# A change to a kernel

A Trainium2 kernel in raw Bass. Each change is traced through the code before it is run; then its result is given, and at the end why.

## The inputs

From the reference program:

~~~python
kernel_name = 'mk_adj_resnorm_d4_adj_r2_f98e9a'
~~~

The reference program's inputs, by name, type and shape:

~~~text
x: float32 [8192, 128]
adj: int32 [8192, 8192]
L0_gnn_attn: float32 [256, 1]
L1_gnn_W: float32 [128, 128]
L1_gnn_a: float32 [256]
L2_gnn_W: float32 [4, 128, 32]
L2_gnn_a: float32 [4, 64, 1]
L3_gnn_W: float32 [128, 128]
L3_gnn_a: float32 [256, 1]
~~~

## The kernel

This version passes the check below. Parts that the changes do not touch are left out, as marked.

~~~python
import concourse.bass as bass
from concourse import mybir
from contextlib import ExitStack
f32 = mybir.dt.float32
bf16 = mybir.dt.bfloat16
i32 = mybir.dt.int32
ALU = mybir.AluOpType
ACT = mybir.ActivationFunctionType
AX = mybir.AxisListType
N = 8192
D = 128
T = N // D
KEY, QRY = D, D + 4
WX = D + 8
EPS = 1e-5
LAYERS = [(1, 0.2, -1e9), (1, 0.2, -1e9), (4, 0.2, -9e15), (1, 0.01, -9e16)]
SLOTS = 16
PACK = 8
WORDS = N // PACK
SEGS = 8
SEG = WORDS // SEGS
HALF = N // 2
SHIFT = (2 ** PACK - 1) * (WORDS // 2)
PROFILE = [(1, 16), (1, 8), (2, 7), (4, 6), (5, 5), (6, 4), (6, 3), (5, 2), (2, 1)]
ROOM = [s for n, s in PROFILE for _ in range(n)]
PAIRS = T // 2
assert len(ROOM) == PAIRS
BIG = 1e30
TW = D + 4
RW = D + SLOTS + 4
R_SLOT, R_Q0, R_Q1, R_ID = D, D + SLOTS, D + SLOTS + 1, D + SLOTS + 2
RX = RW + D + 1
FEW = 8
FORCE = None
GRP = 4
class Chain:
    def __init__(self, eng, sem):
        self.eng, self.sem, self.base, self.count = eng, sem, 0, 0
    def loop(self, i, per):
        self.start, self.per = self.count, per
        self.base = i * per
    def endloop(self, trips):
        assert self.count - self.start == self.per, (self.count - self.start, self.per)
        self.base, self.count = 0, self.start + self.per * trips
    def add(self, ins):
        self.count += 1
        ins.then_inc(self.sem, 1)
    def wait(self):
        self.eng.wait_ge(self.sem, self.base + self.count)
    def link(self, ins):
        self.add(ins)
        self.wait()
def build_program(nc, x, adj, L0_attn, L1_W, L1_a, L2_W, L2_a, L3_W, L3_a, out):
    ctx = ExitStack()
    with ctx:
        def sb(name, shape, dt=f32):
            return ctx.enter_context(nc.sbuf_tensor(name, shape, dt))
        def pb(name, shape, dt=f32):
            return ctx.enter_context(nc.psum_tensor(name, shape, dt))
        def sem(name):
            return ctx.enter_context(nc.semaphore(name))
# ... lines 62 to 65 left out
        WT = sb("WT", [D, 2, D])
# ... lines 67 to 74 left out
        rank_i = sb("rank_i", [D, T], i32)
# ... lines 76 to 78 left out
        class Place:
            def __init__(self, at=0):
                self.at = at
            def take(self, *shape, dt=f32):
                n = 1
                for k in shape:
# ... lines 85 to 97 left out
        X = place.take(T, D)
        AG = place.take(T, D)
        WH = place.take(T, WX)
        KB = place.take(N)
        E = place.take(N)
        A = place.take(N, dt=i32)
        PT = place.take(2, GRP * D)
# ... lines 105 to 107 left out
        TOP = 50688 - 2 * 2 * D - 2 * 2 * TW - TW
# ... lines 109 to 113 left out
        R = place.take(T, RX)
        REC = R[:, :, 0:RW]
        X0 = R[:, :, RW:RX]
        scan_end = place.at
        ADJ = [place.take(HALF, dt=i32) for _ in range(4)]
        SIGN = [place.take(HALF, dt=bf16) for _ in range(2)]
# ... lines 120 to 140 left out
        NC = SLOTS + 1
# ... lines 142 to 163 left out
        SX = R
        IDX = place.take(T, SLOTS, dt=i32)
        IDN = place.take(T, SLOTS, dt=i32)
        PEN = place.take(T, SLOTS)
        QS = place.take(T, 4)
        RID = place.take(T, dt=i32)
        RID1 = place.take(4, dt=i32)
        ISO = place.take(2)
        GW = 2 * SLOTS * TW
        G_AT = place.at
        NB = 4
        G = [place.take(GW) for _ in range(3)]
        G.append(place.take(GW // 2))
        AGP = [place.take(2, D) for _ in range(NB)]
        WT4 = [place.take(2 * SLOTS * 4) for _ in range(NB)]
        mx = [place.take(2 * 4) for _ in range(NB)]
        UE = [place.take(2, D) for _ in range(2)]
# ... lines 181 to 185 left out
        EE = place.take(2, 4 * 2 * D)
        QB = place.take(4 * D)
        place_n = place.take(2 * D)
        ends = place.take(2, 2, 3)
        assert place.at <= TOP, place.at
        XN = R[:, :, RW:RW + D]
        AGL = arena[:, G_AT:G_AT + T * D].rearrange("p (b k f) -> p b k f", k=4, f=D)
# ... lines 193 to 195 left out
        PK = [banks[:, 4 * 512:4 * 512 + WORDS], banks[:, 6 * 512:6 * 512 + WORDS]]
# ... lines 197 to 237 left out
        f_fconst = sem("sparse_constants_ready")
# ... lines 239 to 244 left out
        f_scat = sem("records_sorted")
# ... lines 246 to 248 left out
        f_g = [sem(f"neighbours_gathered{i}") for i in range(NB)]
        f_gfree = sem("gather_buffer_free")
# ... lines 251 to 270 left out
        f_ip = sem("isolated_probs_ready")
        f_im = sem("isolated_multiplied")
        f_agg2 = sem("layer2_sums_ready")
        f_nat = sem("layer2_scattered")
        f_natl = sem("layer2_loaded")
        f_xq = sem("layer3_rows_written")
        f_self = sem("layer3_rows_gathered")
        f_out = sem("output_rows_written")
        d_x = sem("dense_x_loaded")
        d_xs = sem("dense_x_staged")
        d_xT = sem("dense_x_transposed")
        d_xTc = sem("dense_xT_copied")
        d_pr = sem("dense_projected")
# ... lines 284 to 303 left out
        tables = [nc.dram_tensor(f"table{l}", (N + 1, TW), f32).ap() for l in range(4)]
        sorted_rec = nc.dram_tensor("records_in_order", (N + 1, RW), f32).ap()
        layer2_nat = nc.dram_tensor("layer2_by_node", (N, 2 * D), f32).ap()
        rows3 = nc.dram_tensor("layer3_rows", (N, TW), f32).ap()
        adj_units = adj.rearrange("(i t p) (h c) -> i t h p c", t=2, p=D, h=2)
        def unit(i, u):
            if type(i) is int:
                return adj_units[i, u // 2, u % 2, :, :]
            return adj_units[bass.ds(i, 1), u // 2, u % 2, :, :].rearrange("o p c -> p (o c)")
        def table1_rows(p):
            if type(p) is int:
                return tables[1][1 + 2 * p * D:1 + 2 * (p + 1) * D, :].rearrange("(t p) w -> p t w", p=D)
            rows = tables[1][1:N + 1, :].rearrange("(m t p) w -> m p t w", t=2, p=D)
            return rows[bass.ds(p, 1), :, :, :].rearrange("o p t w -> p (o t) w")
        with nc.Block() as block:
            @block.gpsimd
            def _(pool):
                nc.gpsimd.memset(ident[:], 1.0).then_inc(s_zero, 1)
                nc.gpsimd.memset(ones[:], 1.0).then_inc(s_zero, 1)
                nc.gpsimd.memset(A2[:], 0.0).then_inc(s_zero, 1)
                nc.gpsimd.memset(Wext[:], 0.0).then_inc(s_zero, 1)
                pool.wait_ge(s_zero, 4)
                nc.gpsimd.affine_select(out=ident[:], in_=ident[:], compare_op=ALU.is_equal, fill=0.0, base=0,
                                        pattern=[[-1, D]], channel_multiplier=1).then_inc(s_id, 1)
            @block.sync
            def _(sp):
# ... lines 330 to 348 left out
            def _(pe):
                pe.wait_ge(s_id, 1)
                pe.wait_ge(s_load, 17 * 16)
                nc.tensor.transpose(psA[:, 0:D], Wext[:, 1, 0:D], ident[:])
                nc.tensor.transpose(psA[:, D:2 * D], Wext[:, 2, 0:D], ident[:])
                nc.tensor.transpose(psA[:, 2 * D:3 * D], W2nat[:], ident[:]).then_inc(s_wt, 1)
                pe.wait_ge(s_wtc, 1)
                nc.tensor.matmul(psB[:, 0:2], WT[:, 0, :], A1[:], start=True, stop=True)
                nc.tensor.matmul(psB[:, 8:16], WT[:, 1, :], A2[:], start=True, stop=True)
                nc.tensor.matmul(psB[:, 16:18], W2nat[:], A3[:], start=True, stop=True).then_inc(s_wa, 1)
            @block.vector
            def _(dve):
                dve.wait_ge(s_wt, 1)
                nc.vector.tensor_copy(WT[:, :, :], psA[:, 0:2 * D].rearrange("p (k d) -> p k d", k=2)).then_inc(s_wtc, 1)
                nc.vector.tensor_copy(Wext[:, 3, 0:D], psA[:, 2 * D:3 * D])
                nc.vector.tensor_copy(Wext[:, 0, 0:D], ident[:])
                dve.wait_ge(s_wa, 1)
                nc.vector.tensor_copy(Wext[:, 1, KEY:KEY + 1], psB[:, 0:1])
                nc.vector.tensor_copy(Wext[:, 1, QRY:QRY + 1], psB[:, 1:2])
                nc.vector.tensor_copy(Wext[:, 2, KEY:KEY + 8], psB[:, 8:16])
                nc.vector.tensor_copy(Wext[:, 3, QRY:QRY + 1], psB[:, 16:17])
                nc.vector.tensor_copy(Wext[:, 3, KEY:KEY + 1], psB[:, 17:18]).then_inc(s_setup, 1)
                dve.wait_ge(s_setup, 1)
        passes = [(l, h) for l, (heads, _, _) in enumerate(LAYERS) for h in range(heads)]
        GROUPS = T // GRP
        HEADS_END = sum(heads for heads, _, _ in LAYERS[:3]) - 1
        by_head = nc.dram_tensor("sums_by_head", (4, N, D // 4), f32).ap()
        LAY_LINKS = [0, 6, 0, 1]
# ... lines 377 to 464 left out
        def dense_vector(dve):
            ch = Chain(dve, d_ch)
            n = 0
            for l, (heads, slope, neg) in enumerate(LAYERS):
                dve.wait_ge(d_wh, (l + 1) * T)
                for h in range(heads):
# ... lines 471 to 481 left out
                    with dve.Fori(0, T) as t:
# ... lines 483 to 487 left out
                        M = A[:].bitcast(f32)
# ... lines 489 to 504 left out
                with dve.Fori(0, T) as t:
# ... lines 506 to 522 left out
                    ch.link(nc.vector.reduce_sum(small[:, 7:8], E[:, 0:D], AX.X))
                    nc.vector.tensor_scalar(small[:, 8:9], small[:, 7:8], 1.0 / D, EPS, ALU.mult, ALU.add).then_inc(d_var, 1)
                    dve.wait_ge(d_rs, t + (l * T + 1))
                    ch.link(nc.vector.tensor_scalar(xt, xw, small[:, 8:9], None, ALU.mult))
                    ch.endloop(T)
                nc.vector.tensor_copy(small[:, 10:11], small[:, 8:9]).then_inc(d_lay, 1)
        STEPS = T // 2
        TURNS = T // 4
        CONSTS = NC + PACK + 6
        def wait(eng, sem, value):
            if type(value) is not int or value > 0:
                eng.wait_ge(sem, value)
        def of(m, back, pairs=PAIRS):
            return type(m) is not int or 0 <= m - back < pairs
        def tiles(m):
            return slice(2 * m, 2 * m + 2) if type(m) is int else bass.ds(m * 2, 2)
        LAG = 4
        def by_pairs(eng, body):
            for m in range(LAG + 2):
                body(m, m % 2)
            with eng.Fori(LAG // 2 + 1, TURNS) as i:
                body(i * 2, 0)
                body(i * 2 + 1, 1)
            for m in range(PAIRS, PAIRS + LAG):
                body(m, m % 2)
        def turns(eng, body):
            body(0)
            with eng.Fori(1, TURNS) as i:
                body(i)
        with nc.Block() as block:
            @block.gpsimd
            def _(pool):
                nc.gpsimd.iota(count_f, [[1, WORDS]], base=0, channel_multiplier=-(WORDS // D),
                               allow_small_or_imprecise_dtypes=True).then_inc(s_const, 1)
                nc.gpsimd.iota(first, [[WORDS, PACK]], base=1, channel_multiplier=0,
                               allow_small_or_imprecise_dtypes=True).then_inc(s_const, 1)
                nc.gpsimd.iota(cls, [[-1, NC], [0, T]], base=SLOTS, channel_multiplier=0,
                               allow_small_or_imprecise_dtypes=True).then_inc(s_const, 1)
                for c in range(NC):
                    room = 2 * D * sum(r >= SLOTS - c for r in ROOM) if c < SLOTS else N
                    nc.gpsimd.memset(roomy[:, c:c + 1], float(room)).then_inc(s_const, 1)
                nc.gpsimd.memset(strict[:], 1.0).then_inc(s_const, 1)
                nc.gpsimd.memset(wrong, 0.0).then_inc(s_const, 1)
                for b in range(PACK):
                    nc.gpsimd.memset(mask[:, b:b + 1], WORDS << b).then_inc(s_const, 1)
                nc.gpsimd.memset(less_half, -0.5).then_inc(s_const, 1)
                pool.wait_ge(s_const, CONSTS)
                nc.gpsimd.affine_select(out=strict[:], in_=strict[:], compare_op=ALU.is_gt, fill=0.0, base=0,
                                        pattern=[[1, D]], channel_multiplier=-1).then_inc(s_const, 1)
                pool.wait_ge(s_x, 16)
                nc.gpsimd.memset(X0[:, :, D:D + 1], 1.0).then_inc(s_const, 1)
                nc.gpsimd.memset(REC[:, :, R_ID + 1:RW], 0.0).then_inc(s_const, 1)
                nc.gpsimd.iota(REC[:, :, R_ID:R_ID + 1], [[D, T], [0, 1]], base=0, channel_multiplier=1,
                               allow_small_or_imprecise_dtypes=True).then_inc(s_const, 1)
                pool.wait_ge(s_const, CONSTS + 4)
                pool.wait_ge(s_tab0[0], 16 * PAIRS // 2)
                pool.wait_ge(s_tab0[1], 16 * PAIRS // 2)
                pool.wait_ge(s_row0, 16)
                def gather0(i):
                    for j in range(2):
                        pool.wait_ge(l_idx, i * 2 + (j + 1))
                        wait(pool, l_free, i * 2 + (j - 1))
                        if type(i) is not int:
                            pool.nop(nofuse=True)
                        for t in range(2):
                            for k in range(FEW):
                                pool.indirect_dma_start(G0[j][:, t, k, :], None, tables[0],
                                                        bass.IndirectOffsetOnAxis(ap=ix0[j][:, t, k:k + 1], axis=0)).then_inc(l_g[j], 16)
                turns(pool, gather0)
            @block.sync
            def _(sp):
                sp.wait_ge(s_zrow, 1)
                sp.dma_start(tables[0][0:1, :], row0[0:1, :]).then_inc(s_row0, 16)
                for p in range(PAIRS):
                    sp.wait_ge(s_pjc, p + 1)
                    sp.dma_start(tables[0][1 + 2 * p * D:1 + 2 * (p + 1) * D, :].rearrange("(t p) w -> p t w", p=D),
                                 stage[p % 2]).then_inc(s_tab0[p % 2], 16)
                def turn(m, j):
                    rows = table1_rows(m - LAG) if of(m, LAG) else None
                    for u in range(4):
                        if of(m, -1):
                            source = unit(m + 1, u)
                            sp.wait_ge(s_sign, m * 4 + (u + 1))
                            if type(m) is not int:
                                sp.nop(nofuse=True)
                            sp.wait_ge(s_adj[(u + 2) % 4], m * 16 + (16 if u < 2 else 32))
                            sp.dma_start(ADJ[u], source).then_inc(s_adj[u], 16)
                    if of(m, LAG):
# ... lines 611 to 725 left out
            def _(dve):
# ... lines 727 to 734 left out
                def carry():
                    ch.add(nc.vector.memset(small[:, 15:16], 0.0))
                def pick(m, k):
                    dve.wait_ge(s_packed, m * 4 + (2 * k + 2))
                    ch.wait()
                    carry()
                    for g in range(SEGS):
                        last = nc.vector.max(top8[:, k, 8 * g:8 * g + 8], PK[k][:, g * SEG:(g + 1) * SEG])
                    last.then_inc(s_picked, 1)
# ... lines 744 to 825 left out
                def norm0(m, j):
                    dve.wait_ge(l_rs, m + 1)
                    for t in range(2):
                        last = nc.vector.tensor_scalar(x1[j][:, t, :], x1[j][:, t, :], mv0[j][:, t, 0:1], ve0[j][:, t:t + 1],
                                                       ALU.subtract, ALU.mult)
                    last.then_inc(l_x, 1)
# ... lines 832 to 849 left out
                PER = ch.count - before
# ... lines 851 to 860 left out
                ch.link(nc.vector.tensor_tensor_scan(run.rearrange(flat), ind.rearrange(flat), ind.rearrange(flat), 0.0, ALU.add, ALU.max))
                nc.vector.reduce_sum(cnt, ind, AX.X).then_inc(s_cnt, 1)
                dve.wait_ge(s_cntm, 1)
                ch.link(nc.vector.tensor_copy(tot, psS[:, 32:32 + NC]))
# ... lines 865 to 880 left out
                ch.link(nc.vector.reduce_max(small[:, 4:5], small[:, 0:4], AX.X))
                nc.vector.tensor_scalar(bad[:, 0:1], small[:, 4:5], 0.0, 1.0 / D, ALU.is_gt, ALU.mult).then_inc(s_bad, 1)
                dve.wait_ge(s_badm, 1)
                if FORCE == "dense":
                    ch.link(nc.vector.memset(bad_i[:], 1))
                else:
                    ch.link(nc.vector.tensor_scalar(bad_i[:], psS[:, 64:65], 0.0, None, ALU.is_gt))
        def buf(n, p):
            S = ROOM[p]
            return G[n % NB][:, 0:2 * S * TW].rearrange("p (t s w) -> p t s w", t=2, w=TW)
        def wts(n, p, heads):
            S = ROOM[p]
            return WT4[n % NB][:, 0:2 * S * heads].rearrange("p (t s h) -> p t s h", t=2, h=heads)
        ORDER = [(0, PAIRS - 1), (0, 0)] + [(l, p) for l in (1, 2, 3) for p in range(PAIRS)]
        NUM = {lp: n for n, lp in enumerate(ORDER)}
        total_g = [0] * NB
        reach = {}
        for n, (l, p) in enumerate(ORDER):
            total_g[n % NB] += 2 * ROOM[p] * 16
            reach[n] = total_g[n % NB]
        def fast_gpsimd(pool):
            for t in range(T):
                pool.indirect_dma_start(sorted_rec, bass.IndirectOffsetOnAxis(ap=rank_i[:, t:t + 1], axis=0),
                                        REC[:, t, :], None).then_inc(f_scat, 16)
            def gather(l, p):
                n = NUM[l, p]
                if n >= NB:
                    pool.wait_ge(f_gfree, n - NB + 1)
                dst = buf(n, p)
                for t in range(2):
                    for k in range(ROOM[p]):
                        pool.indirect_dma_start(dst[:, t, k, :], None, tables[l],
                                                bass.IndirectOffsetOnAxis(ap=(IDX if l == 2 else IDN)[:, 2 * p + t, k:k + 1], axis=0)).then_inc(f_g[n % NB], 16)
            nc.gpsimd.iota(place_n, [[1, 2 * D]], base=N - 2 * D + 1, channel_multiplier=0,
                           allow_small_or_imprecise_dtypes=True).then_inc(f_fconst, 1)
            for e, at in enumerate((N - 2 * D + 1, 1)):
                nc.gpsimd.iota(ends[:, e, :, :], [[D, 2], [0, 3]], base=at, channel_multiplier=1,
                               allow_small_or_imprecise_dtypes=True).then_inc(f_fconst, 1)
            pool.wait_ge(f_idx, 1)
            for e, p in enumerate((PAIRS - 1, 0)):
                for t in range(2 * p, 2 * p + 2):
                    pool.indirect_dma_start(SX[:, t, 0:D], None, x,
                                            bass.IndirectOffsetOnAxis(ap=RID[:, t:t + 1], axis=0)).then_inc(f_x0, 16)
                gather(0, p)
            pool.wait_ge(f_rank, 16)
            for e in range(2):
                pool.wait_ge(f_pc, e + 1)
                for t in range(2):
                    pool.indirect_dma_start(tables[1], bass.IndirectOffsetOnAxis(ap=RID1[:, 2 * e + t:2 * e + t + 1], axis=0),
                                            stage[e][:, t, :], None).then_inc(f_fix[e], 16)
            for l in (1, 2):
                if l == 1:
                    pool.wait_ge(f_fix[0], 32)
                    pool.wait_ge(f_fix[1], 32)
                else:
                    pool.wait_ge(f_tab[0], 16 * PAIRS // 2)
                    pool.wait_ge(f_tab[1], 16 * PAIRS // 2)
                pool.wait_ge(f_tab0, 16 * l)
                for p in range(PAIRS):
                    gather(l, p)
            for p in range(PAIRS):
                pool.wait_ge(f_agg2, p + 1)
                for t in range(2 * p, 2 * p + 2):
                    pool.indirect_dma_start(layer2_nat, bass.IndirectOffsetOnAxis(ap=RID[:, t:t + 1], axis=0),
                                            SX[:, t, 0:2 * D], None).then_inc(f_nat, 16)
            pool.wait_ge(f_xq, 16 * (PAIRS + 1))
            for t in range(T):
                pool.indirect_dma_start(SX[:, t, 0:TW], None, rows3,
                                        bass.IndirectOffsetOnAxis(ap=RID[:, t:t + 1], axis=0)).then_inc(f_self, 16)
            pool.wait_ge(f_tab[0], 16 * 2 * PAIRS // 2)
            pool.wait_ge(f_tab[1], 16 * 2 * PAIRS // 2)
            pool.wait_ge(f_tab0, 16 * 3)
            for p in range(PAIRS):
                gather(3, p)
                if p >= 4:
                    store(pool, p - 4)
            for p in range(PAIRS - 4, PAIRS):
                store(pool, p)
            pool.wait_ge(f_out, 16 * T)
        def store(pool, p):
            pool.wait_ge(f_x, NUM[3, p] + 1)
            for t in range(2 * p, 2 * p + 2):
                pool.indirect_dma_start(out, bass.IndirectOffsetOnAxis(ap=RID[:, t:t + 1], axis=0),
                                        SX[:, t, 0:D], None).then_inc(f_out, 16)
        def table_rows(l, p):
            return tables[l][1 + 2 * p * D:1 + 2 * (p + 1) * D, :].rearrange("(t p) w -> p t w", p=D)
        def fast_sync(sp):
            with nc.allow_non_contiguous_dma(reason="one column"):
                sp.dma_start(tables[1][1:N + 1, KEY + 1:KEY + 2].rearrange("(t p) w -> p t w", p=D),
                             rank1[:].unsqueeze(2)).then_inc(f_rank, 16)
            sp.wait_ge(f_scat, 16 * T)
            sp.dma_start(SX[:, :, 0:RW], sorted_rec[1:N + 1, :].rearrange("(t p) w -> p t w", p=D)).then_inc(f_rec, 16)
            sp.wait_ge(f_row0, 1)
            sp.dma_start(tables[1][0:1, :], row0[0:1, :]).then_inc(f_tab0, 16)
            for l in (2, 3):
                if l == 3:
# ... lines 977 to 980 left out
                for p in range(PAIRS):
                    sp.wait_ge(f_pc, NUM[l - 1, p] + 1)
                    sp.dma_start(table_rows(l, p), stage[p % 2]).then_inc(f_tab[p % 2], 16)
                    if l == 3:
                        sp.dma_start(rows3[2 * p * D:2 * (p + 1) * D, 0:D].rearrange("(t p) w -> p t w", p=D),
                                     XN[:, 2 * p:2 * p + 2, :]).then_inc(f_xq, 16)
                sp.wait_ge(f_row0, l)
                sp.dma_start(tables[l][0:1, :], row0[0:1, :]).then_inc(f_tab0, 16)
                if l == 3:
                    sp.dma_start(rows3[:, D:TW].rearrange("(t p) w -> p t w", p=D), QS).then_inc(f_xq, 16)
        def fast_scalar(act):
            def iso(c):
                act.wait_ge(f_ie, c + 1)
                if c >= 2:
                    act.wait_ge(f_im, c - 1)
                nc.scalar.activation(EE[:, c % 2, :], EE[:, c % 2, :], ACT.Exp).then_inc(f_ip, 1)
            def exp_w(l, p):
                n = NUM[l, p]
                act.wait_ge(f_e, n + 1)
                w = WT4[n % NB][:, 0:2 * ROOM[p] * LAYERS[l][0]]
                nc.scalar.activation(w, w, ACT.Exp).then_inc(f_w, 1)
            def elu(p):
                act.wait_ge(f_t, p + 1)
                nc.scalar.activation(UE[p % 2], UE[p % 2], ACT.Exp).then_inc(f_u, 1)
            def rstd(m):
                act.wait_ge(f_var, m + 1)
                nc.scalar.activation(lnv[m % NB], ve[m % NB], ACT.Ln).then_inc(f_ln, 1)
                act.wait_ge(f_ln, m + 1)
                nc.scalar.activation(ve[m % NB], lnv[m % NB], ACT.Exp, scale=-0.5).then_inc(f_rs, 1)
            def project(l, p):
                n = NUM[l - 1, p]
# ... lines 1012 to 1021 left out
                if l == 1:
                    act.wait_ge(f_fconst, 3)
                    nc.scalar.copy(stage[n][:, :, D + 1:TW], ends[:, n, :, :])
                    nc.scalar.copy(stage[n][:, :, 0:D + 1], prj[:, :, 0:D + 1]).then_inc(f_pc, 1)
                else:
                    nc.scalar.copy(stage[n % 2], prj[:, :, 0:TW]).then_inc(f_pc, 1)
            def mean(l):
                act.wait_ge(f_mn, (l - 1) * PAIRS)
                act.wait_ge(f_tab0, 16 * (l - 1))
                nc.scalar.activation(row0[0:1, :], acc[0:1, 0:TW], ACT.Copy, scale=1.0 / N).then_inc(f_row0, 1)
            for c in range(T // 4):
                iso(c)
# ... lines 1034 to 1040 left out
            act.wait_ge(f_cs, 2)
            nc.scalar.activation(row0[0:1, :], acc[0:1, 0:TW], ACT.Copy, scale=1.0 / N).then_inc(f_row0, 1)
            for l in (1, 2, 3):
                for q in range(PAIRS + 4):
# ... lines 1045 to 1070 left out
            def iso(c):
                pe.wait_ge(f_ip, c + 1)
                for j in range(4 * c, 4 * c + 4):
                    for t in range(2):
                        e = EE[:, c % 2, (j % 4) * 2 * D + t * D:(j % 4) * 2 * D + (t + 1) * D]
                        last = nc.tensor.matmul(psD[t][:, 0:D + 1], e, X0[:, j, :], start=(j == 0), stop=(j == T - 1))
                last.then_inc(f_im, 1)
# ... lines 1078 to 1095 left out
            def average(l, p):
                n = NUM[l - 1, p]
                pe.wait_ge(f_pc, n + 1)
                if p == 0:
                    pe.wait_ge(f_row0, l - 1)
                for t in range(2):
                    last = nc.tensor.matmul(acc[0:1, 0:TW], ones[:, 0:1], stage[n % 2][:, t, :],
                                            start=(p == 0 and t == 0), stop=(p == PAIRS - 1 and t == 1))
                last.then_inc(f_mn, 1)
            for c in range(T // 4):
                iso(c)
            def sum_pair(p):
                for t in range(2 * p, 2 * p + 2):
                    last = nc.tensor.matmul(acc[:, 300:301], SX[:, t, 0:D], ones[:, 0:1], start=(t == 2), stop=(t == 1))
                return last
# ... lines 1111 to 1122 left out
        def fast_vector(dve):
            ch = Chain(dve, f_ch)
            dve.wait_ge(f_fconst, 3)
            for t in range(T):
                if t >= 8:
                    dve.wait_ge(f_ohm, t - 7)
                nc.vector.tensor_scalar(EE[:, t // 4 % 2, t % 4 * 2 * D:(t % 4 + 1) * 2 * D], place_n, rank1[:, t:t + 1],
                                        qrys0[:, t:t + 1], ALU.is_equal, ALU.mult).then_inc(f_oh, 1)
            nc.vector.reduce_max(small[:, 0:1], keys0[:], AX.X).then_inc(f_kd, 1)
            dve.wait_ge(f_km, 1)
            nc.vector.reduce_max(small[0:1, 1:2], psB[0:1, 0:D], AX.X).then_inc(f_kd, 1)
            dve.wait_ge(f_km, 2)
            slope, neg = LAYERS[0][1], LAYERS[0][2]
# ... lines 1136 to 1138 left out
            MB = QB[:, 2 * D:4 * D]
# ... lines 1140 to 1142 left out
            def iso(c):
                if c >= 2:
                    dve.wait_ge(f_im, c - 1)
                e = EE[:, c % 2, :]
                e3 = e.rearrange("p (j i) -> p j i", j=4)
                ch.link(nc.vector.tensor_tensor(e3, QB[:, 0:2 * D].unsqueeze(1).broadcast_to([D, 4, 2 * D]),
                                                keys0[:, 4 * c:4 * c + 4].unsqueeze(2).broadcast_to([D, 4, 2 * D]), ALU.add))
                ch.link(nc.vector.scalar_tensor_tensor(out=e, in0=e, scalar=slope, in1=e, op0=ALU.mult, op1=ALU.max))
                nc.vector.scalar_tensor_tensor(out=e3, in0=e3, scalar=neg, in1=QB[:, 2 * D:4 * D].unsqueeze(1).broadcast_to([D, 4, 2 * D]),
                                               op0=ALU.add, op1=ALU.subtract).then_inc(f_ie, 1)
            for c in range(T // 4):
                iso(c)
# ... lines 1155 to 1167 left out
            ch.link(nc.vector.tensor_copy(QS[:, T - 2:T, 0], SX[:, T - 2:T, R_Q0]))
            ch.link(nc.vector.tensor_scalar(ISO, SX[:, T - 2:T, R_SLOT], 0.0, None, ALU.is_equal))
            nc.vector.tensor_copy(small[:, 11:12], small[:, 2:3]).then_inc(f_idx, 1)
            nc.vector.tensor_copy(small[:, 12:13], small[:, 2:3]).then_inc(f_idx, 1)
            def score(l, p):
                heads, slope, _ = LAYERS[l]
                n, S = NUM[l, p], ROOM[p]
                dve.wait_ge(f_g[n % NB], reach[n])
                g, w = buf(n, p), wts(n, p, heads)
                m = mx[n % NB][:, 0:2 * heads].rearrange("p (t h) -> p t h", t=2)
                for t in range(2):
                    q = QS[:, 2 * p + t, 0:heads] if l < 3 else SX[:, 2 * p + t, D:D + 1]
                    last = nc.vector.tensor_tensor(w[:, t, :, :], g[:, t, :, D:D + heads],
                                                   q.unsqueeze(1).broadcast_to([D, S, heads]), ALU.add)
                ch.link(last)
                flat = WT4[n % NB][:, 0:2 * S * heads]
                ch.link(nc.vector.scalar_tensor_tensor(out=flat, in0=flat, scalar=slope, in1=flat, op0=ALU.mult, op1=ALU.max))
                if S > 1:
                    for t in range(2):
                        last = nc.vector.tensor_tensor(w[:, t, :, :], w[:, t, :, :],
                                                       PEN[:, 2 * p + t, 0:S].unsqueeze(2).broadcast_to([D, S, heads]), ALU.add)
                    ch.link(last)
                ch.link(nc.vector.tensor_reduce(m, w.rearrange("p t s h -> p t h s"), AX.X, ALU.max))
                for t in range(2):
                    last = nc.vector.tensor_tensor(w[:, t, :, :], w[:, t, :, :],
                                                   m[:, t, :].unsqueeze(1).broadcast_to([D, S, heads]), ALU.subtract)
                last.then_inc(f_e, 1)
            def weigh(l, p):
                heads = LAYERS[l][0]
                n, S = NUM[l, p], ROOM[p]
                dve.wait_ge(f_w, n + 1)
                g, w = buf(n, p), wts(n, p, heads)
                m = mx[n % NB][:, 0:2 * heads].rearrange("p (t h) -> p t h", t=2)
                ch.link(nc.vector.tensor_reduce(m, w.rearrange("p t s h -> p t h s"), AX.X, ALU.add))
                ch.link(nc.vector.reciprocal(m, m))
                for t in range(2):
                    last = nc.vector.tensor_tensor(w[:, t, :, :], w[:, t, :, :],
                                                   m[:, t, :].unsqueeze(1).broadcast_to([D, S, heads]), ALU.mult)
                ch.link(last)
                if l == 1:
                    nc.vector.tensor_copy(IDX[:, 2 * p:2 * p + 2, 0:S], g[:, :, :, D + 1])
                for t in range(2):
                    v = g[:, t, :, 0:D].rearrange("p s (h d) -> p s h d", h=heads)
                    last = nc.vector.tensor_tensor(v, v, w[:, t, :, :].unsqueeze(3).broadcast_to([D, S, heads, D // heads]), ALU.mult)
                ch.link(last)
                dst = SX[:, 2 * p:2 * p + 2, D:2 * D] if l == 2 else AGP[n % NB]
                ins = nc.vector.tensor_reduce(dst, g[:, :, :, 0:D].rearrange("p t s d -> p t d s"), AX.X, ALU.add)
                ins.then_inc(f_gfree, 1)
                dve.wait_ge(f_gfree, n + 1)
                if l == 0 and p == PAIRS - 1:
                    dve.wait_ge(f_im, T // 4)
                    for t in range(2):
                        ch.link(nc.vector.reciprocal(small[:, 8:9], psD[t][:, D:D + 1]))
                        ch.link(nc.vector.tensor_scalar(UE[0][:, t, :], psD[t][:, 0:D], small[:, 8:9], None, ALU.mult))
                        ch.link(nc.vector.tensor_tensor(UE[0][:, t, :], UE[0][:, t, :], dst[:, t, :], ALU.subtract))
                        ch.link(nc.vector.scalar_tensor_tensor(out=dst[:, t, :], in0=UE[0][:, t, :], scalar=ISO[:, t:t + 1],
                                                               in1=dst[:, t, :], op0=ALU.mult, op1=ALU.add))
                if l == 1:
                    nc.vector.tensor_scalar(UE[p % 2], dst, 0.0, None, ALU.min).then_inc(f_t, 1)
                if l == 2:
                    nc.vector.tensor_copy(small[:, 9:10], SX[:, 2 * p + 1, 2 * D - 1:2 * D]).then_inc(f_agg2, 1)
            def residual(l, p):
                n = m = NUM[l, p]
# ... lines 1231 to 1254 left out
                ch.link(last)
                nc.vector.tensor_scalar(ve[m % NB], mv[m % NB][:, :, 1], EPS, None, ALU.add).then_inc(f_var, 1)
            def norm(l, p):
                m = NUM[l, p]
                dve.wait_ge(f_rs, m + 1)
                xp = XN[:, 2 * p:2 * p + 2, :] if l == 2 else SX[:, 2 * p:2 * p + 2, 0:D]
                for t in range(2):
                    last = nc.vector.tensor_scalar(xp[:, t, :], xp[:, t, :], mv[m % NB][:, t, 0:1], ve[m % NB][:, t:t + 1],
                                                   ALU.subtract, ALU.mult)
                last.then_inc(f_x, 1)
            for p in (PAIRS - 1, 0):
                score(0, p)
                weigh(0, p)
                residual(0, p)
                norm(0, p)
            dve.wait_ge(f_pc, 2)
            for l in (1, 2, 3):
                if l == 3:
                    dve.wait_ge(f_self, 16 * T)
                for q in range(PAIRS + 3):
                    if q < PAIRS:
                        score(l, q)
                    if 1 <= q <= PAIRS:
                        weigh(l, q - 1)
                    if l != 2:
# ... lines 1280 to 1292 left out
            def _(pool):
                full = pool.value_load(bad_i[0:1, 0:1], min_val=0, max_val=1)
                with pool.If(full == 0):
                    fast_gpsimd(pool)
            @block.sync
            def _(sp):
                full = sp.value_load(bad_i[0:1, 0:1], min_val=0, max_val=1)
                with sp.If(full == 0):
                    fast_sync(sp)
                with sp.Else():
                    dense_sync(sp)
            @block.tensor
            def _(pe):
                full = pe.value_load(bad_i[0:1, 0:1], min_val=0, max_val=1)
                with pe.If(full == 0):
                    fast_tensor(pe)
                with pe.Else():
                    dense_tensor(pe)
            @block.scalar
            def _(act):
                full = act.value_load(bad_i[0:1, 0:1], min_val=0, max_val=1)
                with act.If(full == 0):
                    fast_scalar(act)
                with act.Else():
                    dense_scalar(act)
            @block.vector
            def _(dve):
                full = dve.value_load(bad_i[0:1, 0:1], min_val=0, max_val=1)
                with dve.If(full == 0):
                    fast_vector(dve)
                with dve.Else():
                    dense_vector(dve)
_INS = ['x', 'adj', 'L0_gnn_attn', 'L1_gnn_W', 'L1_gnn_a', 'L2_gnn_W', 'L2_gnn_a', 'L3_gnn_W', 'L3_gnn_a']
_OUTS = [((8192, 128), 'float32')]
def kernel(**inputs):
# ... lines 1328 to 1333 left out
    for name in _INS:
        a = _np.ascontiguousarray(inputs[name])
        arrays[f"in_{name}_dram"] = a
        args.append(nc.dram_tensor(f"in_{name}_dram", a.shape, _mybir.dt.from_np(a.dtype), kind="ExternalInput").ap())
    for i, (shape, dtype) in enumerate(_OUTS):
        dt = _mybir.dt.from_np(_np.dtype(dtype))
        args.append(nc.dram_tensor(f"out_{i}_dram", shape, dt, kind="ExternalOutput").ap())
# ... lines 1341 to 1345 left out
~~~

## The check

Each version is built for the chip and then run in the instruction-level simulator with its race detector on. The run must end, and the outputs must be finite and agree with the reference within bounds. A version can fail by a data race, a semaphore race, a deadlock, NaN or inf, wrong values, a read of memory that it has not written, or a refusal by the build. The simulator fills memory that was never written with NaN and refuses most reads of bytes that still belong to an earlier tile.

## Change 1, to the kernel above

~~~diff
--- before.py
+++ after.py
@@ -21,10 +21,10 @@
 SEG = WORDS // SEGS
 HALF = N // 2
 SHIFT = (2 ** PACK - 1) * (WORDS // 2)
-PROFILE = [(1, 16), (1, 8), (2, 7), (4, 6), (5, 5), (6, 4), (6, 3), (5, 2), (2, 1)]
+PROFILE = [(1, 16), (1, 10), (2, 8), (4, 7), (8, 6), (10, 5), (12, 4), (12, 3), (10, 2), (4, 1)]
 ROOM = [s for n, s in PROFILE for _ in range(n)]
 PAIRS = T // 2
-assert len(ROOM) == PAIRS
+assert len(ROOM) == T
 BIG = 1e30
 TW = D + 4
 RW = D + SLOTS + 4
@@ -274,7 +274,6 @@
         f_nat = sem("layer2_scattered")
         f_natl = sem("layer2_loaded")
         f_xq = sem("layer3_rows_written")
-        f_self = sem("layer3_rows_gathered")
         f_out = sem("output_rows_written")
         d_x = sem("dense_x_loaded")
         d_xs = sem("dense_x_staged")
@@ -559,7 +558,7 @@
                 nc.gpsimd.iota(cls, [[-1, NC], [0, T]], base=SLOTS, channel_multiplier=0,
                                allow_small_or_imprecise_dtypes=True).then_inc(s_const, 1)
                 for c in range(NC):
-                    room = 2 * D * sum(r >= SLOTS - c for r in ROOM) if c < SLOTS else N
+                    room = D * sum(r >= SLOTS - c for r in ROOM) if c < SLOTS else N
                     nc.gpsimd.memset(roomy[:, c:c + 1], float(room)).then_inc(s_const, 1)
                 nc.gpsimd.memset(strict[:], 1.0).then_inc(s_const, 1)
                 nc.gpsimd.memset(wrong, 0.0).then_inc(s_const, 1)
@@ -885,20 +884,31 @@
                     ch.link(nc.vector.memset(bad_i[:], 1))
                 else:
                     ch.link(nc.vector.tensor_scalar(bad_i[:], psS[:, 64:65], 0.0, None, ALU.is_gt))
-        def buf(n, p):
-            S = ROOM[p]
-            return G[n % NB][:, 0:2 * S * TW].rearrange("p (t s w) -> p t s w", t=2, w=TW)
-        def wts(n, p, heads):
-            S = ROOM[p]
-            return WT4[n % NB][:, 0:2 * S * heads].rearrange("p (t s h) -> p t s h", t=2, h=heads)
+        def room(p):
+            return ROOM[2 * p] + ROOM[2 * p + 1]
+        def groups(p):
+            return [(0, 2)] if ROOM[2 * p] == ROOM[2 * p + 1] else [(0, 1), (1, 2)]
+        def part(buffer, p, a, b, w):
+            S = ROOM[2 * p + a]
+            at = a * ROOM[2 * p] * w
+            return buffer[:, at:at + (b - a) * S * w].rearrange("p (t s w) -> p t s w", t=b - a, w=w)
+        def buf(n, p, a, b):
+            return part(G[n % NB], p, a, b, TW)
+        def wts(n, p, heads, a, b):
+            return part(WT4[n % NB], p, a, b, heads)
         ORDER = [(0, PAIRS - 1), (0, 0)] + [(l, p) for l in (1, 2, 3) for p in range(PAIRS)]
         NUM = {lp: n for n, lp in enumerate(ORDER)}
         total_g = [0] * NB
         reach = {}
         for n, (l, p) in enumerate(ORDER):
-            total_g[n % NB] += 2 * ROOM[p] * 16
+            total_g[n % NB] += (room(p) + (2 if l == 3 else 0)) * 16
             reach[n] = total_g[n % NB]
         def fast_gpsimd(pool):
+            nc.gpsimd.iota(place_n, [[1, 2 * D]], base=N - 2 * D + 1, channel_multiplier=0,
+                           allow_small_or_imprecise_dtypes=True).then_inc(f_fconst, 1)
+            for e, at in enumerate((N - 2 * D + 1, 1)):
+                nc.gpsimd.iota(ends[:, e, :, :], [[D, 2], [0, 3]], base=at, channel_multiplier=1,
+                               allow_small_or_imprecise_dtypes=True).then_inc(f_fconst, 1)
             for t in range(T):
                 pool.indirect_dma_start(sorted_rec, bass.IndirectOffsetOnAxis(ap=rank_i[:, t:t + 1], axis=0),
                                         REC[:, t, :], None).then_inc(f_scat, 16)
@@ -906,16 +916,10 @@
                 n = NUM[l, p]
                 if n >= NB:
                     pool.wait_ge(f_gfree, n - NB + 1)
-                dst = buf(n, p)
                 for t in range(2):
-                    for k in range(ROOM[p]):
-                        pool.indirect_dma_start(dst[:, t, k, :], None, tables[l],
+                    for k in range(ROOM[2 * p + t]):
+                        pool.indirect_dma_start(buf(n, p, t, t + 1)[:, 0, k, :], None, tables[l],
                                                 bass.IndirectOffsetOnAxis(ap=(IDX if l == 2 else IDN)[:, 2 * p + t, k:k + 1], axis=0)).then_inc(f_g[n % NB], 16)
-            nc.gpsimd.iota(place_n, [[1, 2 * D]], base=N - 2 * D + 1, channel_multiplier=0,
-                           allow_small_or_imprecise_dtypes=True).then_inc(f_fconst, 1)
-            for e, at in enumerate((N - 2 * D + 1, 1)):
-                nc.gpsimd.iota(ends[:, e, :, :], [[D, 2], [0, 3]], base=at, channel_multiplier=1,
-                               allow_small_or_imprecise_dtypes=True).then_inc(f_fconst, 1)
             pool.wait_ge(f_idx, 1)
             for e, p in enumerate((PAIRS - 1, 0)):
                 for t in range(2 * p, 2 * p + 2):
@@ -943,14 +947,19 @@
                 for t in range(2 * p, 2 * p + 2):
                     pool.indirect_dma_start(layer2_nat, bass.IndirectOffsetOnAxis(ap=RID[:, t:t + 1], axis=0),
                                             SX[:, t, 0:2 * D], None).then_inc(f_nat, 16)
+            def own(p):
+                for t in range(2 * p, 2 * p + 2):
+                    pool.indirect_dma_start(SX[:, t, 0:TW], None, rows3,
+                                            bass.IndirectOffsetOnAxis(ap=RID[:, t:t + 1], axis=0)).then_inc(f_g[NUM[3, p] % NB], 16)
             pool.wait_ge(f_xq, 16 * (PAIRS + 1))
-            for t in range(T):
-                pool.indirect_dma_start(SX[:, t, 0:TW], None, rows3,
-                                        bass.IndirectOffsetOnAxis(ap=RID[:, t:t + 1], axis=0)).then_inc(f_self, 16)
+            for p in range(NB):
+                own(p)
             pool.wait_ge(f_tab[0], 16 * 2 * PAIRS // 2)
             pool.wait_ge(f_tab[1], 16 * 2 * PAIRS // 2)
             pool.wait_ge(f_tab0, 16 * 3)
             for p in range(PAIRS):
+                if p >= NB:
+                    own(p)
                 gather(3, p)
                 if p >= 4:
                     store(pool, p - 4)
@@ -997,7 +1006,7 @@
             def exp_w(l, p):
                 n = NUM[l, p]
                 act.wait_ge(f_e, n + 1)
-                w = WT4[n % NB][:, 0:2 * ROOM[p] * LAYERS[l][0]]
+                w = WT4[n % NB][:, 0:room(p) * LAYERS[l][0]]
                 nc.scalar.activation(w, w, ACT.Exp).then_inc(f_w, 1)
             def elu(p):
                 act.wait_ge(f_t, p + 1)
@@ -1171,48 +1180,52 @@
             nc.vector.tensor_copy(small[:, 12:13], small[:, 2:3]).then_inc(f_idx, 1)
             def score(l, p):
                 heads, slope, _ = LAYERS[l]
-                n, S = NUM[l, p], ROOM[p]
+                n = NUM[l, p]
                 dve.wait_ge(f_g[n % NB], reach[n])
-                g, w = buf(n, p), wts(n, p, heads)
                 m = mx[n % NB][:, 0:2 * heads].rearrange("p (t h) -> p t h", t=2)
                 for t in range(2):
+                    g, w = buf(n, p, t, t + 1)[:, 0], wts(n, p, heads, t, t + 1)[:, 0]
                     q = QS[:, 2 * p + t, 0:heads] if l < 3 else SX[:, 2 * p + t, D:D + 1]
-                    last = nc.vector.tensor_tensor(w[:, t, :, :], g[:, t, :, D:D + heads],
-                                                   q.unsqueeze(1).broadcast_to([D, S, heads]), ALU.add)
+                    last = nc.vector.tensor_tensor(w, g[:, :, D:D + heads], q.unsqueeze(1).broadcast_to(w.shape), ALU.add)
                 ch.link(last)
-                flat = WT4[n % NB][:, 0:2 * S * heads]
+                flat = WT4[n % NB][:, 0:room(p) * heads]
                 ch.link(nc.vector.scalar_tensor_tensor(out=flat, in0=flat, scalar=slope, in1=flat, op0=ALU.mult, op1=ALU.max))
-                if S > 1:
-                    for t in range(2):
-                        last = nc.vector.tensor_tensor(w[:, t, :, :], w[:, t, :, :],
-                                                       PEN[:, 2 * p + t, 0:S].unsqueeze(2).broadcast_to([D, S, heads]), ALU.add)
+                if ROOM[2 * p] > 1:
+                    for t in range(2):
+                        w = wts(n, p, heads, t, t + 1)[:, 0]
+                        last = nc.vector.tensor_tensor(w, w, PEN[:, 2 * p + t, 0:w.shape[1]].unsqueeze(2).broadcast_to(w.shape), ALU.add)
                     ch.link(last)
-                ch.link(nc.vector.tensor_reduce(m, w.rearrange("p t s h -> p t h s"), AX.X, ALU.max))
+                for a, b in groups(p):
+                    last = nc.vector.tensor_reduce(m[:, a:b, :], wts(n, p, heads, a, b).rearrange("p t s h -> p t h s"), AX.X, ALU.max)
+                ch.link(last)
                 for t in range(2):
-                    last = nc.vector.tensor_tensor(w[:, t, :, :], w[:, t, :, :],
-                                                   m[:, t, :].unsqueeze(1).broadcast_to([D, S, heads]), ALU.subtract)
+                    w = wts(n, p, heads, t, t + 1)[:, 0]
+                    last = nc.vector.tensor_tensor(w, w, m[:, t, :].unsqueeze(1).broadcast_to(w.shape), ALU.subtract)
                 last.then_inc(f_e, 1)
             def weigh(l, p):
                 heads = LAYERS[l][0]
-                n, S = NUM[l, p], ROOM[p]
+                n = NUM[l, p]
                 dve.wait_ge(f_w, n + 1)
-                g, w = buf(n, p), wts(n, p, heads)
                 m = mx[n % NB][:, 0:2 * heads].rearrange("p (t h) -> p t h", t=2)
-                ch.link(nc.vector.tensor_reduce(m, w.rearrange("p t s h -> p t h s"), AX.X, ALU.add))
+                for a, b in groups(p):
+                    last = nc.vector.tensor_reduce(m[:, a:b, :], wts(n, p, heads, a, b).rearrange("p t s h -> p t h s"), AX.X, ALU.add)
+                ch.link(last)
                 ch.link(nc.vector.reciprocal(m, m))
                 for t in range(2):
-                    last = nc.vector.tensor_tensor(w[:, t, :, :], w[:, t, :, :],
-                                                   m[:, t, :].unsqueeze(1).broadcast_to([D, S, heads]), ALU.mult)
+                    w = wts(n, p, heads, t, t + 1)[:, 0]
+                    last = nc.vector.tensor_tensor(w, w, m[:, t, :].unsqueeze(1).broadcast_to(w.shape), ALU.mult)
                 ch.link(last)
                 if l == 1:
-                    nc.vector.tensor_copy(IDX[:, 2 * p:2 * p + 2, 0:S], g[:, :, :, D + 1])
+                    for a, b in groups(p):
+                        nc.vector.tensor_copy(IDX[:, 2 * p + a:2 * p + b, 0:ROOM[2 * p + a]], buf(n, p, a, b)[:, :, :, D + 1])
                 for t in range(2):
-                    v = g[:, t, :, 0:D].rearrange("p s (h d) -> p s h d", h=heads)
-                    last = nc.vector.tensor_tensor(v, v, w[:, t, :, :].unsqueeze(3).broadcast_to([D, S, heads, D // heads]), ALU.mult)
+                    v = buf(n, p, t, t + 1)[:, 0, :, 0:D].rearrange("p s (h d) -> p s h d", h=heads)
+                    last = nc.vector.tensor_tensor(v, v, wts(n, p, heads, t, t + 1)[:, 0].unsqueeze(3).broadcast_to(v.shape), ALU.mult)
                 ch.link(last)
                 dst = SX[:, 2 * p:2 * p + 2, D:2 * D] if l == 2 else AGP[n % NB]
-                ins = nc.vector.tensor_reduce(dst, g[:, :, :, 0:D].rearrange("p t s d -> p t d s"), AX.X, ALU.add)
-                ins.then_inc(f_gfree, 1)
+                for a, b in groups(p):
+                    last = nc.vector.tensor_reduce(dst[:, a:b, :], buf(n, p, a, b)[:, :, :, 0:D].rearrange("p t s d -> p t d s"), AX.X, ALU.add)
+                last.then_inc(f_gfree, 1)
                 dve.wait_ge(f_gfree, n + 1)
                 if l == 0 and p == PAIRS - 1:
                     dve.wait_ge(f_im, T // 4)
@@ -1269,8 +1282,6 @@
                 norm(0, p)
             dve.wait_ge(f_pc, 2)
             for l in (1, 2, 3):
-                if l == 3:
-                    dve.wait_ge(f_self, 16 * T)
                 for q in range(PAIRS + 3):
                     if q < PAIRS:
                         score(l, q)
~~~

### Trace

1. The diff, in order.
 - `PROFILE`, `assert len(ROOM) == T`: room per tile instead of per pair.
 - `f_self` removed.
 - `roomy`: the `2 * D` factor becomes `D`.
 - `room`, `groups`, `part`, `buf`, `wts`: views into `G` and `WT4` per tile or group.
 - `reach`: `room(p)`, plus 2 for layer 3, times 16.
 - `place_n` and `ends` iotas move ahead of the record scatters.
 - `gather`: per-tile slot counts.
 - `own(p)`: row gathers into `SX[:, t, 0:TW]` that increment `f_g[NUM[3, p] % NB]`. Four pairs run early, the rest inside the layer-3 loop.
 - `exp_w` width, and `score`/`weigh` per tile or group.
 - The DVE's `f_self` wait is gone.

2. Room table. The counts 1+1+2+4+8+10+12+12+10+4 give 64 = T, so the assert holds. Tiles: 0→16, 1→10, 2-3→8, 4-7→7, 8-15→6, 16-25→5, 26-37→4, 38-49→3, 50-59→2, 60-63→1. Every boundary after tile 1 is even, so only pair 0 is mixed. All other pairs keep their old room, and tile 1 falls from 16 to 10. `roomy` for thresholds 11 to 16 becomes 128 instead of 256. If the data exceeds that, `bad_i` selects the dense path, which is still a valid route.

3. Do the views fit? `G[0..2]` have 4224 words and `G[3]` has 2112. Pair 0 is n = 1, 2, 34, 66, in buffers 1, 2, 2, 2, and needs 26·132 = 3432 words. Its tile 1 starts at 16·132 = 2112 and ends at 3432. Buffer 3 gets at most pair 1 (n = 3), 16·132 = 2112, an exact fit. `WT4` has 128 words; pair 0 with four heads takes 104, and tile 1 starts at 64. No overrun.

4. Shapes. `buf(n, p, t, t + 1)[:, 0]` is [128, S, 132] and `w` is [128, S, heads]; `q.unsqueeze(1)` broadcasts to it. For pair 31, S = 1 and the `PEN` step is skipped as before. In `weigh`, `v` is [128, S, heads, D/heads] and the weight broadcasts to the same shape. `flat` covers 26·heads contiguous words, exactly what `exp_w` activates. For pair 0 layer 1, `IDX` gets 16 and then 10 columns, and `gather(2, 0)` reads just those. All operands remain in SBUF with ordinary patterns.

5. Pair 0's two reductions before `f_gfree`: the first has no increment, the second does. VectorE is a strict FIFO queue and the increment is attached to its last reader. The two reductions write disjoint halves of `dst`, and `dve.wait_ge(f_gfree, n + 1)` comes before the next use. The same holds for `m[:, a:b, :]` followed by `ch.link(last)`. This closes.

6. Moved iotas. They write `place_n` and `ends`, placed after `R`, while the following scatters read `REC` inside `R` and `rank_i`. DVE still waits `f_fconst` 3 before reading `place_n`, and the scalar engine waits 3 before `ends`. Moving them earlier removes no wait within the block.

7. Removed wait. `f_self >= 16 * T` covered every `SX` row gather before layer 3. Now `score(3, p)` waits `reach[n]`, whose total includes its two `own` DMAs, before reading `SX[:, 2 * p + t, D:D + 1]`. As for `SX` being overwritten too early, `own` starts after `f_xq` reaches 16·33, the same gate as before, and pair p's rows are separate from those of earlier pairs. `store` reads tiles of pair p-4 only. The printed lines show no overlap there. Part of `residual` is left out, so its reads are not judged.

8. Count on `f_g` in layer 3. NUM[3, p] = 66 + p. Pair 0 uses `f_g[2]`, pair 1 `f_g[3]`, pair 2 `f_g[0]`, pair 3 `f_g[1]`, pair 4 (n = 70) `f_g[2]` again. Let B be the total of `f_g[2]` after layer 2. `reach[66]` = B + (26 + 2)·16 = B + 448. `own(0)` to `own(3)` start after all layer-2 scores: `f_xq` needs every `f_pc` of layer 2, which follows those waits. No old wait is left open when they increment.

9. Is `own(4)` ordered after DVE's wait for `reach[66]`? The loop says `if p >= NB: own(p)` and only then `gather(3, p)`. The wait `pool.wait_ge(f_gfree, n - NB + 1)` is inside `gather`, after `own`. Pool's last progress wait before `own(4)` is in `gather(3, 3)`, n = 69: `f_gfree >= 66`. The 66th increment comes from `weigh` of n = 65, pair 31 of layer 2. `score(3, 0)`, n = 66, comes later on DVE. `store` does not run until after `gather(3, 4)`, so it gives nothing. The `f_tab`, `f_tab0` and `f_xq` waits concern layer 3's table and rows, made from layer 2's results. Nothing holds `own(4)` behind `score(3, 0)`.

10. Consequence. `own(4)` adds 32 to `f_g[2]`. While DVE stands at B + 448, the contributors can be `own(0)` (32), the 26 gathers of pair 0 (416) and `own(4)` (32), 480 in all. The threshold can be reached with up to 32 increments of pair 0's gathers missing. Does queue order rescue it? The Trainium skill's DMA page on completion says the engines finish independently and that two in-flight DMAs sharing a semaphore can pass the earlier one's wait before its data lands. So the wait can be met by different sets of increments.

11. Is it the same for p = 5? Before `own(5)`, `gather(3, 4)` waited `f_gfree >= 67`, so `weigh` of n = 66 is done. DVE's order is `score(3, 1)`, then `weigh(3, 0)`, so the wait for `reach[67]` has passed. For p = 31, `gather(3, 30)` waited for 93, so `weigh` of n = 92 is done and the `score` of n = 93 was before it; `own(31)` is n = 97, successor of 93. These close. The hole is at p = 4 alone, because the preceding `gather(3, 3)` looks back across the layer boundary, where `score` does not run ahead of the last `weigh`.

12. Is there a deadlock? Pool issues `gather(3, 4)` after `f_gfree` 67, which DVE reaches using pairs 0 and 1, already issued. `store(p - 4)` needs `f_x` for p-4, while DVE lags by at most three with p issued. The removed wait adds no cycle.

13. Weighing. Capacities, shapes, indices and the removed `f_self` wait close. The one open place is `own(4)` incrementing `f_g[2]` with no order against the DVE wait for `reach[66]`. The missing order follows from the program whatever the timing, though stale data would need an unlucky one; with normal timing the values would be right. A detector that follows ordering should report a semaphore race there. The remaining doubt is whether it credits DMAs on one queue with order.

Verdict before the run: it fails with a semaphore race (chance of passing: 20 in 100).

### Result

The version failed with a semaphore race.

~~~text
SemaphoreRace: Pool (I-5555) increments semaphore 161:neighbours_gathered2 from 3072 to 3088 and is not ordered after DVE (I-14128)'s wait for it >= 3072, which can be met by Pool (I-5314) (incremented it to 2640), Pool (I-5317) (incremented it to 2656), Pool (I-5342) (incremented it to 2672), Pool (I-5345) (incremented it to 2688), Pool (I-5348) (incremented it to 2704), Pool (I-5351) (incremented it to 2720), Pool (I-5354) (incremented it to 2736), Pool (I-5357) (incremented it to 2752), Pool (I-5360) (incremented it to 2768), Pool (I-5363) (incremented it to 2784), Pool (I-5366) (incremented it to 2800), Pool (I-5369) (incremented it to 2816), Pool (I-5372) (incremented it to 2832), Pool (I-5375) (incremented it to 2848), Pool (I-5378) (incremented it to 2864), Pool (I-5381) (incremented it to 2880), Pool (I-5384) (incremented it to 2896), Pool (I-5387) (incremented it to 2912), Pool 
~~~

## Trying a fix

Step 9 found this: `reach[66]` is 2624 + 448 = 3072, the DVE wait, and 3072 to 3088 is the first increment of `own(4)` on `f_g[2]`. The message is cut. `own(p)` has to follow the `f_gfree` wait inside `gather(3, p)`.

~~~diff
--- before.py
+++ after.py
@@ -959,7 +959,7 @@
             pool.wait_ge(f_tab0, 16 * 3)
             for p in range(PAIRS):
+                gather(3, p)
                 if p >= NB:
                     own(p)
-                gather(3, p)
                 if p >= 4:
                     store(pool, p - 4)
~~~

`gather(3, 4)` waits for `f_gfree` 67, which `weigh(3, 0)` raises after the wait for 3072, so `own(4)` now follows that wait; later pairs keep the same order. Totals in `reach` do not change, and `store(pool, p - 4)` still comes last, on other rows, so no cycle appears. What remains is a second fault in layer 3 or in the mixed pair 0 that the stop hid, perhaps on left-out lines. Chance of passing: 86 in 100.

The patched version passed the check.

The run confirms that `own(4)`, issued after `gather(3, 4)`, no longer races; the patched version was not run on a chip. The patch cures the fault: the `f_gfree` wait it relies on follows DVE's wait for `reach[66]`. Only `own(4)` needed that wait, as step 11 shows, so "`own(p)` has to follow" says more than the fault asks. From pair 4 on, the patch gives up issuing a pair's own rows ahead of that pair's neighbour gathers. The gathers themselves, the room per tile and the removal of `f_self` stay. The printed code shows no other place to mend.

## Why change 1 failed

An increment that a wait did not count is safe if it is ordered after that wait or after the increments that the wait counted; `own(4)` had neither. The rule comes from how the check treats semaphores. Before the change `f_self` served the row gathers alone, and its one wait counted all of them.

A chip could be harmed. The Trainium skill's DMA page says DMAs in flight on one semaphore can fill each other's count, with stale data measured. DVE could read a slot of `G[2]` or a pair 0 row of `SX` before it lands; not run here.

The trace in hindsight. Step 9 decided it, asking what holds `own(4)` and finding no later progress wait on DVE than `f_gfree >= 66`. Steps 8 and 10 recount correctly, and step 11 holds too: the hole was at p = 4 alone. The result settles step 13's doubt: one issuing queue earned no credit for order. Step 7 left `residual` open, and step 12's "lags by at most three" rests partly on left-out lines; the patched version passed with both as they were. Step 13's "with normal timing the values would be right" is a guess, not run. Step 13 also lists the removed `f_self` wait among what closes; for pair 0 it does not, since that pair's `SX` rows are now guarded by a count that `own(4)` could help to fill.

To carry over. When DMAs move onto a semaphore shared in rotation by buffers, check that each increment is ordered after the previous user's wait, or after the increments which that wait counts. Try the first reuse after a phase boundary separately, since consumer run-ahead that orders later trips may be missing there.
